# A change to a kernel

A Trainium2 kernel in Tile for eight cores. Each change is traced through the code before it is run; then its result is given, and at the end why.

## The inputs

From the reference program:

~~~python
kernel_name = 'mk_rec_standalone_d1_rec_r8_d2cd60'
_drawn_inputs = setup_float32
def setup_float32(seed: int=0):
    np.random.seed(seed)
    _w = jnp.asarray
    def _rec_inputs():
        import jax
        import jax.numpy as jnp
        _rk = jax.random.key(0)
        r_inputs = -7.10856e-05 + 0.999911 * jax.random.normal(jax.random.fold_in(_rk, 1), (2048, 128, 128), jnp.float32)
        return r_inputs
    r_inputs = _rec_inputs()
    def _L0_rec_setup():
        import jax, jax.numpy as jnp
        import numpy as np
        BS, F, E = (512, 128, 128)
        A, NH = (128, 2)
        key = jax.random.key(0)
        ks = jax.random.split(key, 12)
        s = 0.02
        return {'inputs': jax.random.normal(ks[0], (BS, F, E), dtype=jnp.float32), 'unary_w': jax.random.normal(ks[1], (NH, E), dtype=jnp.float32) * s, 'unary_b': jax.random.normal(ks[2], (NH,), dtype=jnp.float32) * s, 'wq_w': jax.random.normal(ks[3], (A, E), dtype=jnp.float32) * s, 'wq_b': jax.random.normal(ks[4], (A,), dtype=jnp.float32) * s, 'wk_w': jax.random.normal(ks[5], (A, E), dtype=jnp.float32) * s, 'wk_b': jax.random.normal(ks[6], (A,), dtype=jnp.float32) * s, 'wv_w': jax.random.normal(ks[7], (A, E), dtype=jnp.float32) * s, 'wv_b': jax.random.normal(ks[8], (A,), dtype=jnp.float32) * s, 'res_w': jax.random.normal(ks[9], (E, E), dtype=jnp.float32) * s, 'res_b': jax.random.normal(ks[10], (E,), dtype=jnp.float32) * s}
    _L0_rec_all = _L0_rec_setup()
    _L0_rec_in = {k: v for k, v in _L0_rec_all.items() if k in ('unary_w', 'unary_b', 'wq_w', 'wq_b', 'wk_w', 'wk_b', 'wv_w', 'wv_b', 'res_w', 'res_b')}
    del _L0_rec_all
    return {'r_inputs': r_inputs, 'L0_rec_unary_w': _L0_rec_in['unary_w'], 'L0_rec_unary_b': _L0_rec_in['unary_b'], 'L0_rec_wq_w': _L0_rec_in['wq_w'], 'L0_rec_wq_b': _L0_rec_in['wq_b'], 'L0_rec_wk_w': _L0_rec_in['wk_w'], 'L0_rec_wk_b': _L0_rec_in['wk_b'], 'L0_rec_wv_w': _L0_rec_in['wv_w'], 'L0_rec_wv_b': _L0_rec_in['wv_b'], 'L0_rec_res_w': _L0_rec_in['res_w'], 'L0_rec_res_b': _L0_rec_in['res_b']}
def setup_float32(seed=0):
    import zlib
    import numpy as np
    out = dict(_drawn_inputs(seed))
    spreads = {}
    factors = {'L0_rec_unary_b': 200.0,
     'L0_rec_wq_w': 8.0,
     'L0_rec_wq_b': 8.0,
     'L0_rec_wk_w': 8.0,
     'L0_rec_wk_b': 8.0}
    for name, (base, spread) in spreads.items():
        noise = np.random.default_rng([zlib.crc32(name.encode()), seed]).standard_normal(out[name].shape)
        drawn = base * np.exp(spread * noise) if base else spread * noise
        out[name] = jnp.asarray(drawn.astype(out[name].dtype))
    for name, factor in factors.items():
        out[name] = (out[name] * factor).astype(out[name].dtype)
    return out
def setup_inputs():
    return {k: jnp.asarray(v).astype(jnp.bfloat16) for k, v in setup_float32(0).items()}
~~~

## The kernel

This version passes the check below.

~~~python
from concourse import bass, mybir
from concourse.libnrt import logical_to_physical_core_id, PhysicalAddress
from concourse.kernels.custom_comms.operand import get_peer_info
BF = mybir.dt.bfloat16
F32 = mybir.dt.float32
AF = mybir.ActivationFunctionType
ALU = mybir.AluOpType
AX = mybir.AxisListType
NB = 6
CH = 1024
LEAD = 2
NG = 34
NG4 = 33
NG0 = 256 - 3 * NG - 4 * NG4
NGR = (NG0, NG, NG, NG, NG4, NG4, NG4, NG4)
CHUNKS = (NG // 2, NG - 2, NG)
FX = 8
LO, HI = 1e-25, 1e25
XB = 16
def input_shard_spec():
    return {}
def _pa(arm, rank):
    base = arm.logical - arm.logical % 8
    return PhysicalAddress.from_phys(
        logical_to_physical_core_id(base + rank, arm.node_id_4, trn_type="TRN2"), node_id=arm.node_id_4)
def kernel(tc, ins, outs):
    nc = tc.nc
    PE, DV, AC, PO = nc.tensor, nc.vector, nc.scalar, nc.gpsimd
    out = outs[0]
    x = ins["r_inputs"]
    outv = out[:, :, :].rearrange("(g h) f e -> g (h f e)", h=8)
    xg = x[:, :, :].rearrange("(g h) f e -> g (h f e)", h=8)
    pid = nc.sync.partition_id()
    is0 = (pid == 0)
    not0 = (pid > 0)
    far = (pid > 3)
    near = not0 * (pid < 4)
    base = nc.s_assert_within(not0 * (pid * NG - (NG - NG0)) - far * ((pid - 4) * (NG - NG4)), 0, 256 - NG,
                              skip_runtime_bounds_check_because="pid is in range(8)")
    from contextlib import ExitStack
    with ExitStack() as es:
        P1 = es.enter_context(tc.sbuf_pool(name="const", bufs=1))
        TP = es.enter_context(tc.sbuf_pool(name="tp", bufs=6))
        WP = es.enter_context(tc.sbuf_pool(name="wp", bufs=2))
        FP = es.enter_context(tc.sbuf_pool(name="fp", bufs=1))
        MP = es.enter_context(tc.sbuf_pool(name="mp", bufs=3))
        SP = es.enter_context(tc.sbuf_pool(name="sp", bufs=4))
        PQ = es.enter_context(tc.psum_pool(name="pq", bufs=2))
        PS = es.enter_context(tc.psum_pool(name="pst", bufs=2))
        PV = es.enter_context(tc.psum_pool(name="pv", bufs=1))
        PM = es.enter_context(tc.psum_pool(name="pm", bufs=2))
        xt_in = {}
        xring = [P1.tile([128, 4, 256], BF, name=f"x{k}") for k in range(XB)]
        def load_x(g):
            t = xt_in[g] = xring[g % XB]
            src = xg[bass.ds(base + g, 1)].flatten().rearrange("(c p f) -> p c f", p=128, f=256)
            if g == 0:
                for k in range(2):
                    nc.sync.dma_start(out=t[:, 2 * k:2 * k + 2], in_=src[:, 2 * k:2 * k + 2])
            else:
                nc.sync.dma_start(out=t[:], in_=src, **({} if g < NG0 else {"cond": not0 if g < NG4 else near}))
        es.enter_context(tc.manual_schedule(engines={mybir.EngineType.PE, mybir.EngineType.DVE, mybir.EngineType.Activation,
                                                     mybir.EngineType.SP, mybir.EngineType.Pool}))
        load_x(0)
        wraw = P1.tile([128, 4, 128], BF, name="wraw")
        bq2 = P1.tile([2, 2, 64], BF, name="bq2")
        bk2 = P1.tile([2, 2, 64], BF, name="bk2")
        bv2 = P1.tile([2, 64], BF, name="bv2")
        rb2 = P1.tile([2, 64], BF, name="rb2")
        uw = P1.tile([2, 128], BF, name="uw")
        wnames = ("L0_rec_wq_w", "L0_rec_wk_w", "L0_rec_wv_w", "L0_rec_res_w")
        for i in range(4):
            nc.scalar.dma_start(out=wraw[:, i, :], in_=ins[wnames[i]][:, :])
        zero = P1.tile([128, 512], BF, name="zero")
        DV.memset(zero[:], 0.0)
        warm = P1.tile([1, 1], F32, name="warm")
        DV.memset(warm[:], 0.0)
        AC.activation(warm[:], warm[:], AF.Exp)
        for g in range(1, XB):
            load_x(g)
        idb = P1.tile([128, 128], BF, name="idb")
        PO.memset(idb[:], 0.0)
        PO.affine_select(out=idb[:], in_=idb[:], compare_op=ALU.not_equal, fill=1.0, base=0,
                         pattern=[[-1, 128]], channel_multiplier=1)
        for t, n in ((bq2, "L0_rec_wq_b"), (bk2, "L0_rec_wk_b")):
            PO.dma_start(out=t[:], in_=ins[n][:].rearrange("(j o d) -> j o d", j=2, o=1).to_broadcast([2, 2, 64]))
        idf = P1.tile([128, 128], F32, name="idf")
        PO.memset(idf[:], 0.0)
        PO.affine_select(out=idf[:], in_=idf[:], compare_op=ALU.not_equal, fill=1.0, base=0,
                         pattern=[[-1, 128]], channel_multiplier=1)
        PO.dma_start(out=uw[:], in_=ins["L0_rec_unary_w"][:, :])
        for t, n in ((bv2, "L0_rec_wv_b"), (rb2, "L0_rec_res_b")):
            PO.dma_start(out=t[:], in_=ins[n][:].rearrange("(j d) -> j d", j=2))
        hm = P1.tile([128, 4], BF, name="hm")
        DV.memset(hm[:], 0.0)
        for c in range(4):
            DV.memset(hm[32 * c:32 * c + 32, c:c + 1], 1.0 / 64)
        jsum = P1.tile([2, 4, 32], BF, name="jsum")
        DV.memset(jsum[:], 64.0)
        DV.memset(jsum[:, :, 24:32], 0.0)
        rsel = P1.tile([2, 4, 32], BF, name="rsel")
        DV.memset(rsel[:], 0.0)
        wu = P1.tile([128, 8, 32], BF, name="wu")
        DV.memset(wu[:], 0.0)
        c2 = P1.tile([2, 2], BF, name="c2")
        DV.tensor_scalar(out=c2[:], in0=idf[0:2, 0:2], scalar1=-0.5, scalar2=None, op0=ALU.add)
        lsel = P1.tile([2, 128], BF, name="lsel")
        DV.tensor_copy(lsel[:].rearrange("p (l m) -> p l m", l=2), idf[0:2, 0:2].unsqueeze(2).to_broadcast([2, 2, 64]))
        DV.tensor_scalar(out=rsel[:, :, 24:26], in0=idf[0:2, 0:2].unsqueeze(1).to_broadcast([2, 4, 2]), scalar1=128.0,
                         scalar2=None, op0=ALU.mult)
        mpj = P1.tile([128, 4, 2], F32, name="mpj")
        DV.tensor_reduce(out=mpj[:], in_=idf[:].rearrange("p (a k j) -> p a j k", a=4, j=2), axis=AX.X, op=ALU.add)
        m16 = P1.tile([128, 16], F32, name="m16")
        DV.tensor_reduce(out=m16[:], in_=idf[:].rearrange("p (a k j) -> p k a j", a=4, j=2), axis=AX.XY, op=ALU.add)
        mask = P1.tile([128, 3, 2, 2, 64], BF, name="mask")
        m12 = P1.tile([128, 3, 2, 2], F32, name="m12")
        DV.tensor_tensor(out=m12[:].rearrange("p g s h -> p (g s h)"), in0=m16[:, 0:12],
                         in1=m16[:, 12:13].to_broadcast([128, 12]), op=ALU.add)
        for g4 in range(3):
            PO.tensor_copy(mask[:, g4], m12[:, g4].unsqueeze(3).to_broadcast([128, 2, 2, 64]))
        wT = P1.tile([128, 4, 128], BF, name="wT")
        wqT = [wT[:, 0, 0:64], wT[:, 0, 64:128]]
        wkT = [wT[:, 1, 0:64], wT[:, 1, 64:128]]
        wvT = [wT[:, 2, 0:64], wT[:, 2, 64:128]]
        wrT = wT[:, 3, :]
        wqa = P1.tile([128, 64], BF, name="wqa")
        wvs = P1.tile([128, 64], BF, name="wvs")
        bqc = P1.tile([128, 2], F32, name="bqc")
        bk = P1.tile([128, 2], F32, name="bk")
        bv = P1.tile([128, 64], F32, name="bv")
        bvs = P1.tile([128, 64], F32, name="bvs")
        uT = P1.tile([128, 2], BF, name="uT")
        def weights(i0, pw):
            pwb = pw.bitcast(BF)
            for i in range(2):
                PE.transpose(pwb[:, i * 128:(i + 1) * 128], wraw[:, i0 + i, :], idb[:])
            DV.tensor_copy(wT[:, i0:i0 + 2].rearrange("p a b -> p (a b)"), pwb[:, 0:256])
        def prep_qk():
            weights(0, PQ.tile([128, 512], F32, name="pq")[:])
            t64 = SP.tile([128, 64], F32, name="t64")
            DV.tensor_tensor(out=t64[:], in0=wqT[0], in1=wqT[1], op=ALU.add)
            DV.tensor_scalar(out=wqa[:], in0=t64[:], scalar1=0.5, scalar2=None, op0=ALU.mult)
        def prep_bias():
            pb = PQ.tile([128, 512], F32, name="pq")
            PE.matmul(pb[:, 0:2], lhsT=bq2[:].rearrange("p h d -> p (h d)"), rhs=c2[:], start=True, stop=True)
            PE.matmul(pb[:, 2:4], lhsT=bk2[:].rearrange("p h d -> p (h d)"), rhs=idb[0:2, 0:2], start=True, stop=True)
            DV.tensor_copy(bqc[:], pb[:, 0:2])
            DV.tensor_copy(bk[:], pb[:, 2:4])
        def prep_v(pw):
            weights(2, pw)
            t64 = SP.tile([128, 64], F32, name="t64")
            DV.tensor_tensor(out=t64[:], in0=wvT[0], in1=wvT[1], op=ALU.add)
            DV.tensor_scalar(out=wvs[:], in0=t64[:], scalar1=64.0, scalar2=None, op0=ALU.mult)
        def prep_u(pu):
            pub = pu.bitcast(BF)
            PE.matmul(pu[:, 64:128], lhsT=lsel[:], rhs=bv2[:], start=True, stop=True)
            PE.matmul(pu[:, 128:192], lhsT=jsum[:].rearrange("p a b -> p (a b)"), rhs=bv2[:], start=True, stop=False)
            PE.matmul(pu[:, 128:192], lhsT=rsel[:].rearrange("p a b -> p (a b)"), rhs=rb2[:], start=False, stop=True)
            PE.transpose(pub[:, 0:2], uw[:], idb[0:2, 0:2])
            DV.tensor_copy(bv[:], pu[:, 64:128])
            DV.tensor_copy(bvs[:], pu[:, 128:192])
            DV.tensor_copy(uT[:], pub[:, 0:2])
            for s in range(8):
                PO.tensor_copy(wu[:, s, 4 * s:4 * s + 4].rearrange("p (h j) -> p h j", h=2),
                               uT[:].unsqueeze(1).to_broadcast([128, 2, 2]))
        um2 = P1.tile([128, 2, 128], BF, name="um2")
        wz2 = P1.tile([128, 2, 64], BF, name="wz2")
        onec = P1.tile([128, 1], BF, name="onec")
        DV.memset(onec[:], 1.0)
        vts = []
        for k in range(3):
            v = P1.tile([128, 16, 65], BF, name=f"v{k}")
            PO.memset(v[:, :, 64:65], 1.0)
            vts.append(v)
        slots = [P1.tile([128, 7, CH + FX], BF, name=f"slot{i}") for i in range(NB)]
        fslot = slots[(NG - 1) % NB]
        PO.memset(fslot[:, :, CH:], 1.0)
        rv = P1.tile([128, NG, 2, 8], F32, name="rv")
        last = P1.tile([128, CH + FX], BF, name="last")
        DV.memset(last[:, CH:], 1.0)
        cc = es.enter_context(tc.collective(replica_groups=[list(range(8))], shared_outs=[s[:] for s in slots], sems=2 * NB + 1))
        arr, creds, junk = cc.sems[:NB], cc.sems[NB:2 * NB], cc.sems[2 * NB]
        mines = {}
        def exchange(r):
            mine, slot, w = mines.pop(r), slots[r % NB], (CH if r < NG - 1 else CH + FX)
            for arm in tc.SwitchCoreId([mybir.EngineType.Pool], n=128):
                rank = arm.logical % 8
                if rank:
                    pi = get_peer_info(arm.pa, _pa(arm, 0))
                    if r >= NB:
                        cc.wait_inc(creds[r % NB], 1, block_collective=True)
                    w0 = 0 if r < NGR[rank] else CH
                    cc.remote_dma(slot[:, rank - 1, w0:w], mine[:, w0:w], remote_sem=arr[r % NB], pid=pi.peer_pid,
                                  routing_id=pi.peer_routing_id, dma_engine_mask=pi.peer_dma_mask)
                else:
                    if r == 0:
                        cc.wait_entry_barrier(synchronizes=[slot[:]])
                    n, c = 0, r + LEAD
                    for q in range(1, 8):
                        s = _pa(arm, q)
                        n += bin(get_peer_info(s, arm.pa).peer_dma_mask).count("1")
                        if NB <= c < NG:
                            pi = get_peer_info(arm.pa, s)
                            m = pi.peer_dma_mask & -pi.peer_dma_mask
                            cc.remote_sem_update(creds[c % NB], pid=pi.peer_pid, routing_id=pi.peer_routing_id,
                                                 dma_engine_mask=m, release=[slots[c % NB][:]] if q == 1 else [],
                                                 local_sem=junk)
                    if r == NG - 1:
                        cc.wait_inc(junk, 7 * (NG - NB), block_collective=True)
                    cc.wait_inc(arr[r % NB], n, acquire=[slot[:]])
            for q in range(8):
                if r >= NGR[q]:
                    continue
                src = mine[:, 0:CH] if q == 0 else slot[:, q - 1, 0:CH]
                dst = outv[sum(NGR[:q]) + r].rearrange("(c p f) -> p c f", p=128, f=256)
                nc.sync.dma_start(out=dst, in_=src.rearrange("p (c f) -> p c f", f=256), cond=is0)
        def redo():
            xp = x[:, :, :].flatten().rearrange("(c p r e) -> c p r e", p=128, r=2, e=128)
            op = out[:, :, :].flatten().rearrange("(c p f) -> c p f", p=128, f=256)
            DV.memset(um2[:], 0.0)
            DV.memset(wz2[:], 0.0)
            with tc.For_i(0, 1024) as it:
                xi = FP.tile([128, 2, 128], BF, name="xi")
                nc.sync.dma_start(out=xi[:], in_=xp[bass.ds(it, 1)].rearrange("c p r e -> p (c r) e"))
                pt = pm()
                ptb = pt[:].bitcast(BF)
                for r in range(2):
                    PE.transpose(ptb[:, r * 128:(r + 1) * 128], xi[:, r, :], idb[:])
                xt = FP.tile([128, 256], BF, name="fxt")
                DV.tensor_copy(xt[:].rearrange("p (c r) -> p r c", r=2), ptb[:, 0:256].rearrange("p (r c) -> p r c", r=2))
                px = pm()
                for r in range(2):
                    PE.matmul(px[:, 0:4], lhsT=xi[:, r, :], rhs=hm[:], start=(r == 0), stop=(r == 1))
                xb = FP.tile([128, 16, 2], BF, name="fxb")
                DV.memset(xb[:], 0.0)
                DV.tensor_copy(xb[:, 0:4], px[:, 0:4].unsqueeze(2).to_broadcast([128, 4, 2]))
                pqb = pm()
                for h in range(2):
                    PE.matmul(pqb[64 * h:64 * h + 64, 0:2], lhsT=wqa[:], rhs=xb[:, h:4:2, 0], start=True, stop=True)
                qb = FP.tile([128, 2, 2], F32, name="fqb")
                DV.tensor_tensor(out=qb[:], in0=pqb[:, 0:2].unsqueeze(1).to_broadcast([128, 2, 2]),
                                 in1=bqc[:].unsqueeze(2).to_broadcast([128, 2, 2]), op=ALU.subtract)
                xh = xt[:].rearrange("p (s h f) -> p s h f", s=2, h=2)
                q = FP.tile([128, 2, 2, 64], BF, name="fq")
                k = FP.tile([128, 2, 2, 64], BF, name="fk")
                for j in range(2):
                    for w, dst in ((wqT, q), (wkT, k)):
                        pq = PQ.tile([128, 512], F32, name="pq")
                        for h in range(2):
                            PE.matmul(pq[64 * h:64 * h + 64, 0:128].rearrange("p (s f) -> p s f", s=2), lhsT=w[j],
                                      rhs=xh[:, :, h], start=True, stop=True)
                        pq3 = pq[:, 0:128].rearrange("p (s f) -> p s f", s=2)
                        if dst is q:
                            DV.tensor_tensor(out=q[:, :, j], in0=pq3, in1=qb[:, j].unsqueeze(2).to_broadcast([128, 2, 64]),
                                             op=ALU.subtract)
                        else:
                            AC.activation(k[:, :, j], pq3, AF.Identity, bias=bk[:, j:j + 1])
                pq = PQ.tile([128, 512], F32, name="pq")
                for c in range(4):
                    for l in range(2):
                        PE.matmul(pq[64 * l:64 * l + 64, c * 64:c * 64 + 64], lhsT=xh[:, c // 2, c % 2], rhs=wvT[l],
                                  start=True, stop=True)
                v = vts[0]
                DV.tensor_tensor(out=v[:, 0:4, 0:64], in0=pq[:, 0:256].rearrange("p (a b) -> p a b", b=64),
                                 in1=bv[:].unsqueeze(1).to_broadcast([128, 4, 64]), op=ALU.add)
                e = FP.tile([128, 2, 2, 128], BF, name="fe")
                nb = FP.tile([128, 2, 2], F32, name="fnb")
                pr = FP.tile([128, 2, 2, 128], BF, name="fp")
                for h in range(2):
                    ps = PS.tile([128, 512], F32, name="ps")
                    for s_ in range(2):
                        PE.matmul(ps[:, s_ * 128:(s_ + 1) * 128],
                                  lhsT=q[64 * h:64 * h + 64, s_].rearrange("p j f -> p (j f)"),
                                  rhs=k[64 * h:64 * h + 64, s_].rearrange("p l f -> p (l f)"), start=True, stop=True)
                    DV.tensor_reduce(out=nb[:, h], in_=ps[:, 0:256].rearrange("p (s m) -> p s m", s=2), axis=AX.X,
                                     op=ALU.max)
                    DV.tensor_scalar(out=nb[:, h], in0=nb[:, h], scalar1=-0.125, scalar2=None, op0=ALU.mult)
                    for s_ in range(2):
                        AC.activation(pr[:, h, s_], ps[:, s_ * 128:(s_ + 1) * 128], AF.Exp, scale=0.125, bias=nb[:, h, s_:s_ + 1])
                    pe = pm()
                    peb = pe[:].bitcast(BF)
                    for s_ in range(2):
                        PE.transpose(peb[:, s_ * 128:(s_ + 1) * 128], pr[:, h, s_], idb[:])
                    DV.tensor_copy(e[:, h].rearrange("p s n -> p (s n)"), peb[:, 0:256])
                pv = PV.tile([128, 2, 512], F32, name="pv")
                for r in range(2):
                    for j in range(2):
                        for c in range(4):
                            n0, o = j * 64 + r, (r * 2 + j) * 65
                            PE.matmul(pv[32 * c:32 * c + 32, 0, o:o + 65], lhsT=e[:, c % 2, c // 2, n0:n0 + 64 - r:2],
                                      rhs=v[:, c, :], start=True, stop=True, tile_position=(0, 32 * c))
                o4 = pv[:, 0, 0:260].rearrange("p (a b) -> p a b", b=65)
                ri = FP.tile([128, 4], F32, name="fri")
                DV.reciprocal(ri[:], o4[:, :, 64])
                tmp = FP.tile([128, 4, 64], F32, name="ftmp")
                DV.tensor_tensor(out=tmp[:], in0=o4[:, :, 0:64], in1=ri[:].unsqueeze(2).to_broadcast([128, 4, 64]),
                                 op=ALU.mult)
                pz = PQ.tile([128, 512], F32, name="pq")
                for s_ in range(2):
                    PE.matmul(pz[0:32, 0:128], lhsT=wu[:, s_, :], rhs=xt[:, s_ * 128:(s_ + 1) * 128], start=(s_ == 0),
                              stop=(s_ == 1))
                nm = FP.tile([32, 1], F32, name="fnm")
                DV.tensor_reduce(out=nm[:], in_=pz[0:32, 0:128], axis=AX.X, op=ALU.max, negate=True)
                ue = FP.tile([32, 128], BF, name="fue")
                us = FP.tile([32, 1], F32, name="fus")
                AC.activation(ue[:], pz[0:32, 0:128], AF.Exp, bias=nm[:], accum_out=us[:])
                ui = FP.tile([32, 1], F32, name="fui")
                DV.reciprocal(ui[:], us[:])
                DV.tensor_tensor(out=um2[0:32], in0=mask[0:32, 0].rearrange("p s h f -> p s (h f)"),
                                 in1=ue[:].unsqueeze(1).to_broadcast([32, 2, 128]), op=ALU.mult)
                pvs = pm()
                PE.matmul(pvs[0:32, 0:64], lhsT=xb[:].rearrange("p a b -> p (a b)"), rhs=wvs[:], start=True, stop=True)
                w0 = FP.tile([32, 64], F32, name="fw0")
                DV.tensor_tensor(out=w0[:], in0=pvs[0:32, 0:64], in1=bvs[0:32], op=ALU.add)
                DV.tensor_scalar(out=w0[:], in0=w0[:], scalar1=ui[:], scalar2=None, op0=ALU.mult)
                DV.tensor_tensor(out=wz2[0:32], in0=w0[:].unsqueeze(1).to_broadcast([32, 2, 64]),
                                 in1=mpj[0:32, 0].unsqueeze(2).to_broadcast([32, 2, 64]), op=ALU.mult)
                po = pm()
                for r in range(2):
                    o = po[:, r * 128:(r + 1) * 128]
                    PE.matmul(o, lhsT=um2[:].rearrange("p s a -> p (s a)")[:, r::2], rhs=wz2[:].rearrange("p j d -> p (j d)"),
                              start=True, stop=False)
                    PE.matmul(o, lhsT=xt[:, r:256:2], rhs=wrT, start=False, stop=True)
                ot = FP.tile([128, 256], BF, name="fot")
                DV.tensor_tensor(out=ot[:], in0=po[:, 0:256], in1=tmp[:].rearrange("p a b -> p (a b)"), op=ALU.add)
                nc.sync.dma_start(out=op[bass.ds(it, 1)].rearrange("c p f -> p (c f)"), in_=ot[:], cond=is0)
        S = {}
        def batch(g):
            return (0, 0) if g == 0 else ((g - 1) // 3 + 1, (g - 1) % 3)
        def groups(b):
            return [0] if b == 0 else [g for g in range(3 * b - 2, 3 * b + 1) if g < NG]
        def pm():
            return PM.tile([128, 512], F32, name="pm")
        done = set()
        def loaded(g):
            if g in done and g + XB < NG:
                load_x(g + XB)
            done.add(g)
        def pq():
            return PQ.tile([128, 512], F32, name="pq")
        def st_T(g, pt=None):
            xin = xt_in[g]
            d = S.setdefault(g, {})
            ptb = (PM.tile([128, 512], F32, name="pm")[:] if pt is None else pt).bitcast(BF)
            for p in range(4):
                for r in range(2):
                    PE.transpose(ptb[:, p * 256 + r * 128:p * 256 + (r + 1) * 128], xin[:, p, r * 128:(r + 1) * 128], idb[:])
            xt = TP.tile([128, 1024], BF, name="xt")
            AC.copy(xt[:].rearrange("p (a c r) -> p a r c", a=4, r=2), ptb.rearrange("p (a r c) -> p a r c", a=4, r=2))
            d["xt"] = xt
            loaded(g)
        def st_xb(g, small, copy=None):
            d = S.setdefault(g, {})
            xin = xt_in[g]
            px = small[:, 0:16]
            for p in range(4):
                for r in range(2):
                    PE.matmul(px[:, 4 * p:4 * p + 4], lhsT=xin[:, p, r * 128:(r + 1) * 128], rhs=hm[:],
                              start=(r == 0), stop=(r == 1))
            b, k = batch(g)
            if k == 0:
                S["xb", b] = TP.tile([128, 4, 4, 4, 2], BF, name="xb", bufs=3)
                DV.memset(S["xb", b][:, :, len(groups(b)):], 0.0)
            xb = S["xb", b]
            (copy or AC.copy)(xb[:, :, k], px.rearrange("p (a c) -> p a c", a=4).unsqueeze(3).to_broadcast([128, 4, 4, 2]))
            d["xb"] = xb
            loaded(g)
        def st_qb(g, small):
            d = S[g]
            pqb = small[:, 0:8]
            for h in range(2):
                PE.matmul(pqb[64 * h:64 * h + 64].rearrange("p (a s) -> p a s", a=4), lhsT=wqa[:],
                          rhs=d["xb"][:, :, batch(g)[1], h::2, 0], start=True, stop=True)
            qb = SP.tile([128, 2, 8], F32, name="qb", bufs=5)
            DV.tensor_tensor(out=qb[:], in0=pqb.unsqueeze(1).to_broadcast([128, 2, 8]),
                             in1=bqc[:].unsqueeze(2).to_broadcast([128, 2, 8]), op=ALU.subtract)
            d["qb"] = qb
        def xhead(d, h):
            return d["xt"][:].rearrange("p (s h f) -> p s h f", h=2, f=64)[:, :, h, :]
        def st_Q(g, j, pool=None):
            d = S[g]
            if j == 0:
                d["q"] = WP.tile([128, 8, 2, 64], BF, name="q")
            pq = PQ.tile([128, 512], F32, name="pq") if pool is None else pool.tile([128, 512], F32, name="ps")
            for h in range(2):
                PE.matmul(pq[64 * h:64 * h + 64, :].rearrange("p (a b) -> p a b", b=64), lhsT=wqT[j], rhs=xhead(d, h),
                          start=True, stop=True)
            DV.tensor_tensor(out=d["q"][:, :, j], in0=pq[:].rearrange("p (s f) -> p s f", s=8),
                             in1=d["qb"][:, j, :].unsqueeze(2).to_broadcast([128, 8, 64]), op=ALU.subtract)
        def st_K(g, l, pool=None):
            d = S[g]
            if l == 0:
                d["k"] = WP.tile([128, 8, 2, 64], BF, name="k")
            pq = PQ.tile([128, 512], F32, name="pq") if pool is None else pool.tile([128, 512], F32, name="ps")
            for h in range(2):
                PE.matmul(pq[64 * h:64 * h + 64, :].rearrange("p (a b) -> p a b", b=64), lhsT=wkT[l], rhs=xhead(d, h),
                          start=True, stop=True)
            AC.activation(d["k"][:, :, l], pq[:].rearrange("p (s f) -> p s f", s=8), AF.Identity, bias=bk[:, l:l + 1])
        def st_V(g, qd, pool=None):
            d = S[g]
            v = d["v"] = vts[g % 3]
            xt4 = d["xt"][:].rearrange("p (s h f) -> p s h f", s=8, h=2)
            pq = PQ.tile([128, 512], F32, name="pq") if pool is None else pm()
            for s in range(4):
                for h in range(2):
                    c = (s * 2 + h) * 64
                    for l in range(2):
                        PE.matmul(pq[64 * l:64 * l + 64, c:c + 64], lhsT=xt4[:, qd * 4 + s, h], rhs=wvT[l],
                                  start=True, stop=True)
            DV.tensor_tensor(out=v[:, qd * 8:qd * 8 + 8, 0:64], in0=pq[:].rearrange("p (a b) -> p a b", b=64),
                             in1=bv[:].unsqueeze(1).to_broadcast([128, 8, 64]), op=ALU.add)
        def st_E(g, qd):
            d = S[g]
            if qd == 0:
                d["e"] = WP.tile([128, 2, 8, 128], BF, name="e")
            pst = [PS.tile([128, 512], F32, name="ps") for _ in range(2)]
            for s in range(4):
                sm = qd * 4 + s
                for h in range(2):
                    PE.matmul(pst[h][:, s * 128:(s + 1) * 128],
                              lhsT=d["k"][64 * h:64 * h + 64, sm].rearrange("p l f -> p (l f)"),
                              rhs=d["q"][64 * h:64 * h + 64, sm].rearrange("p l f -> p (l f)"),
                              start=True, stop=True)
            for h in range(2):
                AC.activation(d["e"][:, h, qd * 4:qd * 4 + 4, :].rearrange("p s n -> p (s n)"), pst[h][:], AF.Exp, scale=0.125)
        def st_Z(b):
            gs = groups(b)
            pz = PQ.tile([128, 512], F32, name="pq")[:, 0:128]
            for sub in range(2 * len(gs)):
                for p in range(4):
                    PE.matmul(pz[32 * p:32 * p + 32], lhsT=wu[:, sub, :],
                              rhs=S[gs[sub // 2]]["xt"][:, (2 * p + sub % 2) * 128:(2 * p + sub % 2 + 1) * 128],
                              start=(sub == 0), stop=(sub == 2 * len(gs) - 1))
            nm = SP.tile([128, 1], F32, name="nm")
            DV.tensor_reduce(out=nm[:], in_=pz, axis=AX.X, op=ALU.max, negate=True)
            S["u", b] = [pz, nm]
        def st_ue(b):
            pz, nm = S["u", b]
            ue = SP.tile([128, 128], BF, name="ue")
            us = SP.tile([128, 1], F32, name="us")
            AC.activation(ue[:], pz, AF.Exp, bias=nm[:], accum_out=us[:])
            S["u", b] = [WP.tile([128, 3, 2, 128], BF, name="um"), us, ue]
            st_um(b, range(1))
        def st_um(b, g4s):
            um, ue = S["u", b][0], S["u", b][2]
            for g4 in g4s:
                PO.tensor_tensor(out=um[:, g4], in0=mask[:, g4].rearrange("p s h f -> p s (h f)"),
                                 in1=ue[:].unsqueeze(1).to_broadcast([128, 2, 128]), op=ALU.mult)
        def st_vs(b, small):
            pvs = small[:, 64:128]
            for h in range(2):
                PE.matmul(pvs[64 * h:64 * h + 64], lhsT=S["xb", b][:].rearrange("p a g c j -> p (a g c j)")[:, 64 * h:64 * h + 64],
                          rhs=wvs[:], start=True, stop=True)
            S["w0", b] = pvs
        def st_w0(b):
            w0 = SP.tile([128, 64], F32, name="w0")
            DV.tensor_tensor(out=w0[:], in0=S["w0", b], in1=bvs[:], op=ALU.add)
            S["w0", b] = w0
        def st_wz(b):
            um, us, ue = S["u", b]
            ui = SP.tile([128, 1], F32, name="ui")
            DV.reciprocal(ui[:], us[:])
            ri = SP.tile([128, 8], F32, name="ri")
            PO.tensor_scalar(out=ri[:], in0=mpj[:].rearrange("p a j -> p (a j)"), scalar1=ui[:], scalar2=None, op0=ALU.mult)
            wz = SP.tile([128, 4, 2, 64], BF, name="wz")
            PO.tensor_tensor(out=wz[:].rearrange("p a j d -> p (a j) d"), in0=S["w0", b][:].unsqueeze(1).to_broadcast([128, 8, 64]),
                             in1=ri[:].unsqueeze(2).to_broadcast([128, 8, 64]), op=ALU.mult)
            S["u", b] = (um, wz, ue)
        def st_check(k):
            v = rv[:, 0 if k == 0 else CHUNKS[k - 1]:CHUNKS[k]].rearrange("p g a b -> p (g a b)")
            mm = SP.tile([128, 2], F32, name="mm")
            DV.tensor_reduce(out=mm[:, 0:1], in_=v, axis=AX.X, op=ALU.min)
            DV.tensor_reduce(out=mm[:, 1:2], in_=v, axis=AX.X, op=ALU.max)
            lo = SP.tile([128, 1], F32, name="lo")
            DV.tensor_scalar(out=lo[:], in0=mm[:, 0:1], scalar1=LO, scalar2=None, op0=ALU.is_ge)
            DV.scalar_tensor_tensor(out=last[:, CH + k:CH + k + 1], in0=mm[:, 1:2], scalar=HI, in1=lo[:],
                                    op0=ALU.is_le, op1=ALU.mult)
        def st_PV(g, hf):
            d = S[g]
            pv = PV.tile([128, 2, 512], F32, name="pv")
            for pp in range(2):
                p = hf * 2 + pp
                for r in range(2):
                    for j in range(2):
                        for c in range(4):
                            s, h = c // 2, c % 2
                            sm = 2 * p + s
                            n0 = j * 64 + r
                            o = (r * 2 + j) * 65
                            PE.matmul(pv[32 * c:32 * c + 32, pp, o:o + 65], lhsT=d["e"][:, h, sm, n0:n0 + 64 - r:2],
                                      rhs=d["v"][:, sm * 2 + h, :], start=True, stop=True, tile_position=(0, 32 * c))
            o4 = pv[:, :, 0:260].rearrange("p q (a b) -> p q a b", b=65)
            ri = rv[:, g, hf].rearrange("p (q a) -> p q a", q=2)
            DV.reciprocal(ri, o4[:, :, :, 64])
            d["o4"] = o4, ri
        def st_norm(g, hf):
            d = S[g]
            o4, ri = d["o4"]
            tmp = d["tmp", hf] = WP.tile([128, 2, 4, 64], BF, name="tmp", bufs=4)
            DV.tensor_tensor(out=tmp[:], in0=o4[:, :, :, 0:64],
                             in1=ri.unsqueeze(3).to_broadcast([128, 2, 4, 64]), op=ALU.mult)
            if hf == 1 and g + 1 in CHUNKS:
                st_check(CHUNKS.index(g + 1))
        def st_add(g, hf):
            d = S[g]
            if hf == 0:
                mines[g] = MP.tile([128, CH], BF, name="mine") if g < NG - 1 else last
            (PO if g < NG - 1 else DV).tensor_tensor(out=mines[g][:, hf * 512:hf * 512 + 512], in0=d["rs", hf][:],
                             in1=d["tmp", hf][:].rearrange("p q a b -> p (q a b)"), op=ALU.add)
        def st_R(g, hf):
            d = S[g]
            b, g4 = batch(g)
            um, wz = S["u", b][:2]
            pr = PM.tile([128, 512], F32, name="pm")
            p4 = pr[:].rearrange("p (q r a) -> p r q a", q=2, r=2)
            for r in range(2):
                PE.matmul(p4[:, r], lhsT=um[:, g4].rearrange("p s a -> p (s a)")[:, r::2],
                          rhs=wz[:, hf * 2:hf * 2 + 2].rearrange("p q j d -> p q (j d)"), start=(r == 0), stop=False,
                          skip_group_check=True)
            for pp in range(2):
                p = hf * 2 + pp
                for r in range(2):
                    PE.matmul(p4[:, r, pp], lhsT=d["xt"][:, p * 256 + r:(p + 1) * 256:2], rhs=wrT, start=False, stop=True,
                              skip_group_check=True)
            rs = d["rs", hf] = SP.tile([128, 512], BF, name="rs")
            if hf == 0:
                AC.copy(rs[:], pr[:])
            else:
                DV.tensor_copy(rs[:], pr[:])
        T = st_T
        def PVn(g, hf):
            st_PV(g, hf)
            st_norm(g, hf)
        pd = PV.tile([128, 2, 512], F32, name="pv")
        def warm_up(k):
            for i in range(k):
                PE.matmul(pd[:, 0, :], lhsT=zero[:, 0:128], rhs=zero[:], start=True, stop=True)
        warm_up(7)
        prep_qk()
        T(0)
        st_xb(0, pm())
        T(1, pd[:, 1, :])
        prep_bias()
        prep_v(pq()[:])
        st_K(0, 0)
        st_qb(0, pm())
        st_Q(0, 0, PS)
        st_K(0, 1, PS)
        st_Q(0, 1)
        prep_u(pd[:, 0, :])
        st_xb(1, pm())
        st_V(0, 0)
        T(2)
        st_V(0, 1)
        st_qb(1, pm())
        st_xb(2, pm())
        for t in range(NG + 1):
            n, b, f, z = t + 1, t - 1, t + 3, t + 2
            q_ok, e_ok, f_ok = n < NG, t < NG, f < NG
            u = (z + 2) // 3 if t else 0
            z_ok = z < NG and (t == 0 or z % 3 == 0 or z == NG - 1)
            if q_ok:
                st_K(n, 0)
                st_V(n, 0, PM)
                st_Q(n, 0)
            if e_ok:
                st_E(t, 0)
            if t:
                st_PV(b, 0)
            if z < NG:
                small = pm()
                if z_ok:
                    st_vs(u, small)
                st_qb(z, small)
                if z_ok:
                    st_w0(u)
            if t:
                st_norm(b, 0)
            if q_ok:
                st_V(n, 1, PM)
                st_K(n, 1)
                st_Q(n, 1)
            if e_ok:
                st_E(t, 1)
            if t:
                st_PV(b, 1)
            if z_ok:
                st_Z(u)
            if t:
                st_norm(b, 1)
            if z_ok:
                st_ue(u)
            if t:
                st_R(b, 0)
                st_add(b, 0)
                st_R(b, 1)
            if z_ok:
                st_wz(u)
            if f_ok:
                st_xb(f, pq(), DV.tensor_copy)
            if t:
                st_add(b, 1)
            if z_ok:
                st_um(u, range(1, len(groups(u))))
            if f_ok:
                T(f)
            if t:
                exchange(b)
        okr = P1.tile([128, 2], BF, name="okr")
        DV.tensor_reduce(out=okr[:, 0:1], in_=fslot[:, :, CH:],
                         axis=AX.XY, op=ALU.min)
        DV.tensor_reduce(out=okr[:, 1:2], in_=last[:, CH:], axis=AX.X, op=ALU.min)
        ok = P1.tile([128, 1], BF, name="ok")
        DV.tensor_tensor(out=ok[:], in0=okr[:, 0:1], in1=okr[:, 1:2], op=ALU.mult)
        pc = pm()
        PE.matmul(pc[0:1, 0:1], lhsT=ok[:], rhs=onec[:], start=True, stop=True)
        cnt = P1.tile([1, 1], mybir.dt.int32, name="cnt")
        DV.tensor_copy(cnt[:], pc[0:1, 0:1])
        nok = nc.values_load(cnt[0:1, 0:1], min_val=0, max_val=128)
        with tc.If(nok < 128, preferred_fallthrough_block=False):
            redo()
~~~

## The check

Each version is built for the chip and then run in the instruction-level simulator with its race detector on. The run must end, and the outputs must be finite and agree with the reference within bounds. A version can fail by a data race, a semaphore race, a deadlock, NaN or inf, wrong values, a read of memory that it has not written, or a refusal by the build. The simulator fills memory that was never written with NaN and refuses most reads of bytes that still belong to an earlier tile. Tile gives a tile its slot at its first write; tiles of one tag take their slots in the order in which the code first writes them, while other ready work may be reordered; a deadlock over slots is found when the kernel is built. The race detector takes semaphore waits and drains, with what follows from them, as order. Queue order serves between TensorE's matmuls and transposes, except in the row-tile case below; on another engine it does not order a compute instruction's write after an earlier compute instruction's read, whatever the distance. It also counts as data races, when nothing orders them, two engines on one PSUM bank and 32-partition quadrant, reads included; two matmuls from different row tiles of one tiling mode into one bank and quadrant; and two Pool instructions in which different Q7 cores both read or both write the same 16 partitions, the cores being counted from each operand's start partition. A wait on an engine's compute instruction covers its earlier compute instructions. Most reads of SBUF or PSUM bytes last written under another tensor's name are refused, padding included.

## Change 1, to the kernel above

~~~diff
--- before.py
+++ after.py
@@ -9,8 +9,8 @@
 NB = 6
 CH = 1024
 LEAD = 2
-NG = 34
-NG4 = 33
+NG = 35
+NG4 = 34
 NG0 = 256 - 3 * NG - 4 * NG4
 NGR = (NG0, NG, NG, NG, NG4, NG4, NG4, NG4)
 CHUNKS = (NG // 2, NG - 2, NG)
~~~

### Trace

1. The diff, hunk by hunk.
- `NG = 35` (was 34) alters the trip count `range(NG + 1)`, `rv`, `CHUNKS`, `fslot`, the last batch and the exchange counts.
- `NG4 = 34` (was 33) alters the load conditions and `base` for ranks 4 to 7.
- Derived: NG0 = 256 - 105 - 136 = 15 (was 22), which also selects the unconditional loads through `g < NG0`.

2. Coverage. NGR = (15, 35, 35, 35, 34, 34, 34, 34), and 15 + 105 + 136 = 256. For pid 1, `base` is 35 - 20 = 15. For pid 4 it is 140 - 20 = 120 = 15 + 105. For pid 7 it is 245 - 20 - 3 = 222, and 222 + 34 = 256. The output offsets `sum(NGR[:q]) + r` agree. The value 222 exceeds the asserted 256 - NG = 221, as 223 exceeded 222 before. The runtime check is skipped, and the g = 34 load is off where `near` is 0. Coverage is exact.

3. Final partial batch. `groups(11)` is [31, 32, 33] and `groups(12)` is [34], where previously group 33 closed a full batch. So `z_ok` holds at z = 33 and again at z = 34. Is a `um` slot (WP, two buffers) short? um(10) is last read by R(30) at t = 31; um(12) is written at t = 32, after um(11) at t = 31. The slot is free in code order. `xb` (three buffers): batch 12 takes the slot of batch 9, whose readers are long past. The line `DV.memset(S["xb", b][:, :, len(groups(b)):], 0.0)` fills the two absent groups. `st_Z(12)` runs sub = 0 and 1 with start and stop on those. `st_um(u, range(1, 1))` does nothing, and only `um[:, 0]` is read for g = 34.

4. Exchange. At r = 34 the slot is 34 % 6 = 4, and `fslot = slots[(NG - 1) % NB]` is also slot 4, so the flags match. Credits go out for c = 6..34, 29 values times 7 peers = 203, and the `junk` wait is 7 * 29 = 203. Ranks 4 to 7 send from `w0 = CH` at r = 34, the flags only. `CHUNKS` is (17, 33, 35), so three checks run, at g = 16, 32 and 34. Counts close.

5. Input ring. XB = 16, and the opening loop `for g in range(1, XB): load_x(g)` reaches g = 15. Which condition does g = 15 take? `**({} if g < NG0 else {"cond": not0 if g < NG4 else near})` with NG0 = 15 gives `cond: not0`. On core 0, `not0` is 0, so that DMA moves nothing. Formerly NG0 was 22, so all sixteen ring tiles had unconditional first loads, and later skipped loads left old finite data in place.

6. Does anything else write x15 on core 0? `xring` is made by `P1.tile` with no memset. The ring index is g % 16, so tile 15 is touched by g = 15 and g = 31 only. `loaded(15)` calls `load_x(31)`, again `cond: not0`. No line fills it on core 0.

7. Does core 0 read it? The loop has no rank test round compute. At t = 12, f = 15: `st_xb(15, pq(), DV.tensor_copy)` issues `lhsT=xin[:, p, r * 128:(r + 1) * 128]` with xin = x15. Then `T(15)` transposes the same tile. Both read bytes never written on core 0, which the simulator holds as NaN.

8. Could the result be harmless because core 0 stores only r < 15? The read itself is already a fault. It also spreads: batch 5 is groups 13, 14, 15, and `st_Z(5)` accumulates `wu[:, sub, :]` products of all three into one `pz`. Zero columns of `wu` times NaN are NaN, so groups 13 and 14, which core 0 does store, are spoiled too. `rv[:, 15]` would carry NaN into `st_check` as well.

9. Space. `rv` grows by 2 * 8 * 4 = 64 bytes per partition; no other tile grows. The printed lines give no reason for a refusal over that.

10. Weighing. Credits, offsets and the last batch hold. The one fault is certain on every schedule: core 0's x15 has no writer, and its first reader is the matmul in `st_xb(15)`. The expected report is a read of memory never written; the same bytes would otherwise be reported as NaN on the way, the second possibility. The forecast is G.

Verdict before the run: it reads memory that it has not written, or goes out of bounds (chance of passing: 4 in 100).

### Result

The version read memory that it had not written, or went out of bounds.

~~~text
concourse.bass_interp.WorkerFailure: Worker process crashed during simulation: 1 (exit code 1)
Worker 1 raised RuntimeError: Attempt to read data for sbuf tensor x15_141 (id: 21) accessed memory that's uninitialized
~~~

## Trying a fix

Steps 5 to 7 found this: `x15_141` is ring tile x15, whose first load became `cond: not0` when NG0 fell to 15 against XB = 16. The 1 in "Worker 1" is a process number; the message names no core. The repair must make all XB first loads unconditional.

~~~diff
--- before.py
+++ after.py
@@ -59,5 +59,5 @@
                     nc.sync.dma_start(out=t[:, 2 * k:2 * k + 2], in_=src[:, 2 * k:2 * k + 2])
             else:
-                nc.sync.dma_start(out=t[:], in_=src, **({} if g < NG0 else {"cond": not0 if g < NG4 else near}))
+                nc.sync.dma_start(out=t[:], in_=src, **({} if g < max(NG0, XB) else {"cond": not0 if g < NG4 else near}))
         es.enter_context(tc.manual_schedule(engines={mybir.EngineType.PE, mybir.EngineType.DVE, mybir.EngineType.Activation,
                                                      mybir.EngineType.SP, mybir.EngineType.Pool}))
~~~

Core 0 now loads group 15 of the input, inside its 256 groups, so x15 holds finite data and the skipped load at g = 31 leaves it in place. The result for group 15 is not stored by core 0. No tile or semaphore count changes. The last single-group batch and the 203 credits, hidden by the early stop, recount correctly; a fault there or in the conditional loads is the remaining risk. Chance of passing: 92 in 100.

The patched version passed the check.

The run confirms that the unwritten read is gone and that no second fault showed in the exchange or the last batch; the patched version was not run on a chip. The patch cures the fault and gives up no part of the change, only one skipped load on core 0. "The repair must make all XB first loads unconditional" is too strong: a memset of x15 before its first load would also give it finite bytes.

## Why change 1 failed

The rule, that most reads of bytes never written are refused, here the matmul's in `st_xb(15)`, comes from the check. A conditional DMA whose condition is 0 writes nothing, and the `xring` tiles have no memset. By the code only core 0 skips this load, since `not0` is 0 there alone.

In the passing kernel NG0 = 22 exceeded XB = 16, so every tile's first load was unconditional.

A chip (not run) could be harmed if the stale bytes decode as NaN or inf: `st_Z` accumulates group 15 with 13 and 14, which core 0 stores, and zero weights do not cancel NaN. Finite stale bytes would be multiplied by zero there, unless they overflow on the way, and core 0 does not store its own group 15. Finite stale bytes also enter `rv[:, 15]`, so `st_check` may send the run to `redo`, which recomputes the output.

The trace in hindsight. The forecast was right. Steps 5 to 7 decided it. The recounts hold: NG0 15, base 15, 120 and 222, credits 7 * 29 = 203, chunks 17, 33 and 35, `rv` growth 64 bytes. The first result settles the doubt between an unwritten read and a later NaN. The spread through `st_Z` in step 8 was not run, since the simulator stopped at the read. The pass of the patched version agrees with steps 2 to 4 and 9, which found coverage, the last batch, the exchange and the space in order.

To carry over. When a change lowers a per-core count that also decides which DMA loads are unconditional, check that on every core that reads a ring tile either its first load still runs or something else writes the bytes before the read, here NG0 against XB.
